# A change to a kernel

A Trainium2 kernel in raw Bass. Each change is traced through the code before it is run; then its result is given, and at the end why.

## The inputs

The reference program's inputs, by name, type and shape:

~~~text
x: float32 [8, 256, 128]
ctx_1024: float32 [8, 256, 128]
mask_BxS_ik0: int32 [8, 256]
mask_Bx1x1xS2_ff0: float32 [8, 1, 1, 256]
L0_ffn_W1: float32 [512, 128]
L0_ffn_b1: float32 [512]
L0_ffn_W2: float32 [128, 512]
L0_ffn_b2: float32 [128]
L1_xattn_Wq: float32 [128, 1024]
L1_xattn_Wkv: float32 [128, 2048]
L1_xattn_Wout: float32 [1024, 128]
L1_xattn_bout: float32 [128]
L1_ffn_bn_gamma: float32 [128]
L1_ffn_bn_beta: float32 [128]
L1_ffn_w_q: float32 [2048, 128]
L1_ffn_keys_p: float32 [8, 32, 2, 128]
L1_ffn_down: float32 [8192, 128]
L1_ffn_up: float32 [8192, 128]
L2_xattn_Wq: float32 [128, 128]
L2_xattn_bq: float32 [128]
L2_xattn_Wk: float32 [128, 128]
L2_xattn_bk: float32 [128]
L2_xattn_Wv: float32 [128, 128]
L2_xattn_bv: float32 [128]
L2_xattn_Wo: float32 [128, 128]
L2_xattn_bo: float32 [128]
L2_ffn_w_red: float32 [128, 16]
L2_ffn_wg: float32 [8, 16]
L2_ffn_W1: float32 [8, 128, 256]
L2_ffn_b1: float32 [8, 256]
L2_ffn_W2: float32 [8, 256, 128]
L2_ffn_b2: float32 [8, 128]
L3_xattn_Wq: float32 [128, 1024]
L3_xattn_Wk: float32 [128, 1024]
L3_xattn_Wv: float32 [128, 1024]
L3_xattn_Wo: float32 [1024, 128]
L3_ffn_gate_w: float32 [8, 128]
L3_ffn_we_gate: float32 [8, 128, 128]
L3_ffn_we_up: float32 [8, 128, 128]
L3_ffn_we_down: float32 [8, 128, 128]
L3_ffn_ws_gate: float32 [256, 128]
L3_ffn_ws_up: float32 [256, 128]
L3_ffn_ws_down: float32 [128, 256]
~~~

## The kernel

This version passes the check below. Parts that the changes do not touch are left out, as marked.

~~~python
from contextlib import ExitStack
import concourse.bass as bass
from concourse import mybir
from concourse.alu_op_type import AluOpType as ALU
ACT = mybir.ActivationFunctionType
AX = mybir.AxisListType.X
F32 = mybir.dt.float32
BF16 = mybir.dt.bfloat16
I32 = mybir.dt.int32
U32 = mybir.dt.uint32
P = 128
D = 128
BATCH, SEQ = 8, 256
TOKENS = BATCH * SEQ
TILES = TOKENS // P
# ... lines 16 to 20 left out
GROUP = 512
GROUPS = TOKENS // GROUP
TPG = GROUP // P
# ... lines 24 to 31 left out
    layer.ctx, layer.xn, layer.ln, layer.stat, layer.stages = c["ctx"], c["xn"], c["ln"], c["stat"], c["stages"]
class Wide:
    def __init__(self, kind, base, number):
        self.kind, self.wide, self.number = kind, True, number
# ... lines 36 to 38 left out
        self.after = dict(base, ctx=base["ctx"] + BATCH, xn=base["xn"] + TPB * BATCH, ln=base["ln"] + BATCH,
                          stat=base["stat"] + 7 * BATCH, stages=base["stages"] + 1)
class Narrow:
    def __init__(self, kind, base, number):
        self.kind, self.wide, self.number = kind, False, number
        take_counts(self, base)
        self.after = dict(base, ctx=base["ctx"] + (BATCH if kind == "raw" else 0), xn=base["xn"] + TPB * BATCH, ln=base["ln"] + BATCH,
                          stat=base["stat"] + 7 * BATCH, stages=base["stages"] + 1)
    def g(self, b):
        return BATCH * self.number + b
# ... lines 49 to 52 left out
def build(nc, w, out, layers):
    with ExitStack() as ctx:
        def sb(name, shape, dt=F32):
            return ctx.enter_context(nc.sbuf_tensor("sb_" + name, shape, dt))
        def sem(name):
            return ctx.enter_context(nc.semaphore(name))
        x = sb("x", [P, TILES, D])
        xn_all = sb("xn_all", [P, TILES, D])
        xnT_all = sb("xnT_all", [P, TOKENS])
        ident = sb("ident", [P, P])
# ... lines 63 to 73 left out
        scratch = sb("scratch", [P, 8])
# ... lines 75 to 78 left out
        xn = sb("xn", [P, TPB, D])
# ... lines 80 to 83 left out
        both = sb("both", [P, 4096])
# ... lines 85 to 122 left out
        psum = ctx.enter_context(nc.psum_tensor("bank", [P, 8 * GROUP], F32))
        bank = [psum[:, i * GROUP:(i + 1) * GROUP] for i in range(8)]
# ... lines 125 to 140 left out
        xn_ready = sem("xn_ready")
# ... lines 142 to 144 left out
        n_s, n_max, n_t, n_qa, n_st = sem("n_s"), sem("n_max"), sem("n_t"), sem("n_qa"), sem("n_st")
# ... lines 146 to 179 left out
        S = dict(
# ... lines 181 to 187 left out
        plan, now = [], zero
        for kind in kinds[:layers]:
# ... lines 190 to 197 left out
        for A in plan:
# ... lines 199 to 203 left out
        ffn = feed_forward(nc, ctx, sb, sem, S, w)
# ... lines 205 to 209 left out
        def _(sp):
# ... lines 211 to 227 left out
            for A in layers_attn:
                more = A is not layers_attn[-1]
                if A.kind == "keys":
                    sp.wait_ge(ffn.lnT_done, 3 * GROUPS)
# ... lines 232 to 245 left out
                if A is layers_attn[0]:
                    for kind, pairs in layer_weights:
                        if kind.startswith("ffn"):
                            ffn.loads(sp, kind)
                        for dst, name in pairs:
                            src = w["bq2" if name == "bq2row" else name]
                            if name in ("bo1", "bo2", "bq2row"):
                                src = src.rearrange("p o -> o p").broadcast_to([P, D])
                            sp.dma_start(dst[:], src).then_inc(w_in[layer_of[kind]], 16)
            for kind, pairs in layer_weights:
                sp.wait_ge(w_in[layer_of[kind]], 16 * (len(pairs) or ffn.n_loads(kind)))
            sp.wait_ge(w_in[1], 16 * ffn.n_loads("ffn0"))
# ... lines 258 to 260 left out
            if plan[-1].kind == "ffn3":
                for g in range(GROUPS):
                    sp.wait_ge(ffn.added[3], g + 2)
                    tiles = slice(TPG * g, TPG * g + TPG)
                    sp.dma_start(out[:, tiles, :], x[:, tiles, :]).then_inc(out_done, 16)
                sp.wait_ge(out_done, 16 * GROUPS)
            else:
                sp.wait_ge(stage_done, len(plan))
# ... lines 269 to 274 left out
            return bass.AP(tensor=flat.tensor, offset=flat.offset, ap=[list(flat.ap[0]), [32, 4], [D + 8, 4], [1, 8]])
        AHEAD = (1, 2, 3, 6)
        def narrow_steps():
# ... lines 278 to 284 stand in the diff
                pe.wait_ge(xn_ready, A.xn + TPB * m + TPB)
                if m > 0:
                    pe.wait_ge(n_copied, 3 * A.g(m - 1) + 3)
                for i in range(TPB):
                    last = pe.transpose(bank[2][:, i * P:(i + 1) * P], xn[:, i, :], ident[:])
                back = m - 3
                if biased_kind and back >= 0:
                    pe.wait_ge(n_fin, 2 * A.g(back) + 2)
                    for i in range(TPB):
                        last = pe.transpose(bank[2][:, SEQ + i * P:SEQ + (i + 1) * P],
                                            heads_all[:, TPB * back + i, :], ident[:])
# ... lines 296 to 441 left out
            for b in narrow_steps():
# ... lines 443 to 474 left out
                        pe.wait_ge(n_ot, 2 * A.g(b) + 1)
                        out_product(m - 3, bank[0])
# ... lines 477 to 486 stand in the diff
                if biased_kind:
                    if m >= 1:
# ... lines 489 to 492 left out
                    act.activation(XO[:, 0:width], bank[2][:, 0:width], ACT.Copy).then_inc(n_xnT, 1)
                else:
                    if m >= 2:
                        act.wait_ge(n_s, 3 * A.g(m - 2) + 3)
                    act.activation(QTN[:, m % 2, :], bank[2][:, 0:SEQ], ACT.Copy).then_inc(n_xnT, 1)
            def ahead_of_all():
# ... lines 499 to 503 left out
                for n, home in enumerate(AHEAD):
                    act.wait_ge(pre_done, 4 + n + 1)
                    act.activation(values_all[:, TPG * n:TPG * n + TPG, :],
                                   bank[home][:].rearrange("p (t d) -> p t d", t=TPG), ACT.Copy).then_inc(pre_out, 1)
# ... lines 508 to 512 left out
            def copy_half(n, k):
                at = 3 * A.g(n) + k
                act.wait_ge(n_s, at + 1)
                if 3 * n + k >= 2:
                    act.wait_ge(n_max, at - 1)
                act.activation(halves[:, at % 2, :], psum[:, 2 * GROUP:4 * GROUP], ACT.Copy).then_inc(n_copied, 1)
            def queries_out(b):
                for half_ in range(2):
# ... lines 521 to 523 left out
                    act.activation(QA[:, 2 * half_:2 * half_ + 2, :],
                                   bank[4 + half_][:].rearrange("p (s n) -> p s n", s=2), ACT.Copy).then_inc(n_qa, 1)
# ... lines 526 to 531 left out
            def heads_out(b, half_):
# ... lines 533 to 535 left out
                act.activation(OTN[:, half_ * GROUP:(half_ + 1) * GROUP], bank[half_][:], ACT.Copy).then_inc(n_ot, 1)
            def turned_heads(back, home):
                act.wait_ge(n_ln, A.lns(BATCH + back - (BATCH - 3)))
                act.wait_ge(n_out, back)
                act.activation(XO[:, SEQ:2 * SEQ], home[:, SEQ:2 * SEQ], ACT.Copy).then_inc(n_xnT, 1)
# ... lines 541 to 550 left out
            for b in narrow_steps():
# ... lines 552 to 568 left out
                if biased_kind and m < BATCH:
                    queries(m)
                if b == 3 and not biased_kind:
# ... lines 572 to 577 stand in the diff
                dve.wait_ge(newton_step, LN_CHAIN * (A.ln + m + 1))
                if m >= 1:
                    dve.wait_ge(n_ln, A.lns(m - 1))
                    if not biased_kind:
                        dve.wait_ge(n_xa, A.g(m - 1) + 1)
                for i in range(TPB):
                    dve.tensor_scalar(xn[:, i, :], x[:, TPB * m + i, :], mv[:, i, 0:1], rstd[:, i:i + 1],
                                      ALU.subtract, ALU.mult).then_inc(xn_ready, 1)
# ... lines 586 to 607 left out
            def maxima(n, k):
# ... lines 609 to 612 left out
                reduce_half(n, k, 0, psum[:, 0:2 * GROUP]).then_inc(n_half, 1)
                dve.wait_ge(n_copied, at + 1)
                reduce_half(n, k, 2, halves[:, at % 2, :]).then_inc(n_max, 1)
            def reduce_half(n, k, r, src):
                i = 1 if k < 2 else 0
                flat = XA[:, n % 2, i].rearrange("p s d -> p (s d)")
                if k < 2:
                    first, dims = 2 * k * D + (0 if k else 16) + 32 * r, [[32, 2], [D, 2]]
                    src = src.rearrange("p (r s n) -> p r s n", r=2, s=2)
                else:
                    first, dims = 16 + 32 * r, [[32, 2], [2 * D - 16, 2], [D, 2]]
                    src = src.rearrange("p (r h s n) -> p r h s n", r=2, h=2, s=2)
                to = bass.AP(tensor=flat.tensor, offset=flat.offset + first, ap=[list(flat.ap[0])] + dims)
                return dve.tensor_reduce(to, src, AX, ALU.max, negate=True)
            def finish(b, half_):
                g = 2 * A.g(b) + half_
                dve.wait_ge(n_back, g + 1)
                src = bank[6 + half_][:].rearrange("p (s i r c) -> p s i r c", s=2, i=TPB, r=4)
# ... lines 631 to 690 left out
        def narrow_pool(pool, A):
            biased_kind = A.kind == "bias"
            def key_forms(m):
# ... lines 694 to 699 left out
                src = keys_all[:, m * SEQ:(m + 1) * SEQ] if biased_kind else ctxT[:]
# ... lines 701 to 734 left out
            def bias_residual(m):
                pool.wait_ge(xn_ready, A.xn + TPB * m + TPB)
# ... lines 737 to 773 left out
        def wide_parts(eng, step):
            for u in range(STEPS):
                step("first", 0, u)
# ... lines 777 to 779 left out
            for u in range(STEPS):
                step("last", BATCH - 1, u)
        def steps_back(b, u, n):
# ... lines 783 to 789 stand in the diff
            def heads(b, u):
                return A.pairs // 2 + STEPS * b + u
            def norm(b):
                pe.wait_ge(xn_ready, A.xn + TPB * b + TPB)
                if not known_below(b, 1):
                    pe.wait_ge(w_v_out, A.values + 4 * b)
                for i in range(TPB):
                    last = pe.transpose(bank[6][:, i * P:(i + 1) * P], xn[:, i, :], ident[:])
# ... lines 798 to 911 left out
            weighted(last_b, 2)
            transposes(last_b, 6)
# ... lines 914 to 920 stand in the diff
                return A.pairs // 2 + STEPS * b + u
            def queries_keys(b, j):
                act.wait_ge(w_qk, pair(b, j) + 1)
                act.activation(QK[:, j, :, :], bank[7][:].rearrange("p (a n) -> p a n", a=2), ACT.Copy)\
# ... lines 925 to 935 left out
            def copy_pt(b, t):
# ... lines 937 to 940 left out
                act.activation(PTW[:, t % 2, :, :, P:2 * P], bank[5][:].rearrange("p (h i q) -> p h i q", h=2, i=TPB),
                               ACT.Copy).then_inc(w_pt[1], 1)
# ... lines 943 to 967 left out
            last_b = BATCH - 1
            heads_out(last_b, 2)
# ... lines 970 to 975 stand in the diff
            def penalty(b):
                if A.kind == "rows":
# ... lines 978 to 980 left out
            def normalise(b):
                dve.wait_ge(newton_step, LN_CHAIN * (A.ln + b + 1))
                for i in range(TPB):
                    dve.tensor_scalar(xn[:, i, :], x[:, TPB * b + i, :], mv[:, i, 0:1], rstd[:, i:i + 1],
                                      ALU.subtract, ALU.mult).then_inc(xn_ready, 1)
# ... lines 986 to 993 left out
            def values(b, v):
# ... lines 995 to 998 left out
                dve.tensor_copy(VW[:, kt, half_ * GROUP:(half_ + 1) * GROUP], bank[6][:]).then_inc(w_v_out, 1)
# ... lines 1000 to 1006 left out
            def maxima(b, t):
# ... lines 1008 to 1015 left out
                dve.memset(scratch[:, 1:2], 0.0).then_inc(w_turn, 1)
# ... lines 1017 to 1092 left out
        def wide_pool(pool, A):
            def step(part, b, u):
# ... lines 1095 to 1102 left out
                if u == 1 and A.kind == "rows":
                    pool.wait_ge(xn_ready, A.xn + TPB * b + TPB)
                    xb = x[:, bass.ds(TPB * b, TPB), :]
                    pool.tensor_tensor(xb, xb, bo1[:].unsqueeze(1).broadcast_to([P, TPB, D]), ALU.add)\
                        .then_inc(biased, 1)
            if A.kind == "rows":
                pool.wait_ge(w_in[layer_of[A.kind]], 16 * WIDE_LOADS[A.kind])
# ... lines 1110 to 1129 stand in the diff
            base = A.stat + 7 * b
            for i in range(TPB):
                dve.bn_stats(batch_stats[:, i, :], x[:, TPB * b + i, :]).then_inc(stat_step, 1)
# ... lines 1133 to 1199 left out
        self.kind = kind
        take_counts(self, base)
        self.index = int(kind[3:])
        norms = 3 if kind == "ffn1" else 2
        self.after = dict(base, xn=base["xn"] + TILES, ln=base["ln"] + norms,
                          stat=base["stat"] + EARLY + 2 * TPB + 6 + (GROUPS + 4 if norms == 3 else 0),
                          stages=base["stages"] + 1)
# ... lines 1207 to 1209 left out
PK_HEADS, NK, TOPK = 8, 32, 8
BANDS = ((0, 1, 8, 0), (1, 2, 4, 8), (2, 4, 2, 12), (4, 8, 1, 16))
CANDIDATES = 20
EXPERTS = 8
CAPACITY = 640
def feed_forward(nc, ctx, sb, sem, S, w):
    x, xn_all, xnT_all, ident, identB = (S[n] for n in ("x", "xn_all", "xnT_all", "ident", "identB"))
    bank, outT, QT, OT, both, KM, VP = (S[n] for n in ("bank", "outT", "QT", "OT", "both", "KM", "VP"))
    stats, mv, veps, vbits, rstd = (S[n] for n in ("stats", "mv", "veps", "vbits", "rstd"))
    onesB, w_in, const_in, psum = S["onesB"], S["w_in"], S["const_in"], S["psum"]
    stat_step, seed_ready, newton_step, xn_ready = (S[n] for n in ("stat_step", "seed_ready", "newton_step", "xn_ready"))
    stage_done, setup_done, scratch, early_step = (S[n] for n in ("stage_done", "setup_done", "scratch", "early_step"))
    W1T, W2T = sb("W1T", [P, 512]), sb("W2T", [P, 512])
    b1c, b2c = sb("b1c", [P, 4]), sb("b2c", [P, 1])
# ... lines 1224 to 1227 left out
    WKQ, keysT = sb("WKQ", [P, 16, P]), sb("keysT", [P, 512])
    AK = QT[:, 0:2, :].rearrange("p a b -> p (a b)")
    downT, up = sb("downT", [P, NE_USED]), sb("up", [P, CHUNKS, D])
    gamma, beta = sb("gamma", [P, 1]), sb("beta", [P, 1])
# ... lines 1232 to 1242 left out
    f1b = sb("f1b", [P, 16])
# ... lines 1244 to 1248 left out
    gateW = sb("gateW", [P, 2, EXPERTS])
    WG, WU, WD = (sb(n, [P, EXPERTS, P]) for n in ("WG", "WU", "WD"))
    SG, SU, SD = (sb(n, [P, 2, P]) for n in ("SG", "SU", "SD"))
    sel = sb("sel", [P, EXPERTS, P], BF16)
    iota8 = sb("iota8", [P, EXPERTS])
    before = sb("before", [P, P], BF16)
# ... lines 1255 to 1269 left out
    tern_step = sem("tern_step")
    lnT_done, xnT_ready = sem("lnT_done"), sem("xnT_ready")
    up_done = [sem(f"up_done{i}") for i in range(4)]
# ... lines 1273 to 1275 left out
    back_done = [sem(f"back_done{i}") for i in range(4)]
    added = [sem(f"added{i}") for i in range(4)]
    ak_done, ak_ready = sem("ak_done"), sem("ak_ready")
    bn_step, bn_ready = sem("bn_step"), sem("bn_ready")
    xb_ready, sim_done, sims_ready = sem("xb_ready"), sem("sim_done"), sem("sims_ready")
# ... lines 1281 to 1287 left out
    lg_done = sem("lg_done")
# ... lines 1289 to 1296 left out
    down_done = [sem("down_done2"), sem("down_done3")]
# ... lines 1298 to 1301 left out
    F = Programs()
    F.lnT_done, F.added, F.WKQ, F.sums = lnT_done, added, WKQ, mixed
# ... lines 1304 to 1315 left out
    def weights_in(eng, A):
        eng.wait_ge(w_in[layer_no[A.kind]], 16 * len(lists[A.kind]))
# ... lines 1318 to 1328 left out
    def early_moments(dve, A):
        dve.wait_ge(early_step, EARLY * (A.index + 1))
# ... lines 1331 to 1334 left out
    def normalise(dve, lo, hi):
        for i in range(lo, hi):
            dve.tensor_scalar(xn_all[:, i, :], x[:, i, :], mv[:, i, 0:1], rstd[:, i:i + 1],
                              ALU.subtract, ALU.mult).then_inc(xn_ready, 1)
    def early_norms(dve, A):
        dve.wait_ge(newton_step, LN_CHAIN * (A.ln + 1))
        normalise(dve, 0, EARLY)
    def norm_vector(dve, A):
        tile_stats(dve, EARLY, TILES, A.stat + EARLY + 3)
# ... lines 1344 to 1359 stand in the diff
        for i in range(TPG):
            last = pe.transpose(home[:, i * P:(i + 1) * P], outT[:, i * P:(i + 1) * P], ident[:])
        last.then_inc(back_done[A.index], 1)
    def add_vector(dve, A, g, home):
        dve.wait_ge(back_done[A.index], g + 1)
        if A.index == 3:
            dve.wait_ge(sh_added, g + 1)
        xg = x[:, bass.ds(TPG * g, TPG), :]
        dve.tensor_tensor(xg, home[:].rearrange("p (i d) -> p i d", i=TPG), xg, ALU.add).then_inc(added[A.index], 1)
    def known_zero(g):
        return isinstance(g, int) and g == 0
# ... lines 1371 to 1374 left out
    def with_adds(dve, A, home, body, before_last):
        dve.nop().then_inc(added[A.index], 1)
        groups(dve, body)
        before_last()
        add_vector(dve, A, GROUPS - 1, home)
# ... lines 1380 to 1383 left out
    def abs_sums(act):
        act.wait_ge(w_in[1], 16 * len(lists["ffn0"]))
        act.activation(absjunk, W1T[:], ACT.Abs, accum_out=abssum[:, 0:1]).then_inc(abs_ready, 1)
# ... lines 1387 to 1398 stand in the diff
                          start=True, stop=True).then_inc(up_done[0], 1)
            if not known_zero(g):
                back_tensor(pe, A, g - 1, bank[5])
            if known_zero(g):
                pe.wait_ge(tern_step, 8)
# ... lines 1404 to 1410 left out
        back_tensor(pe, A, GROUPS - 1, bank[5])
    def scalar0(act, A):
        weights_in(act, A)
        norm_scalar(act, A)
        def body(g):
            for s in range(4):
                act.wait_ge(up_done[0], 4 * g + s + 1)
                if not known_zero(g):
                    act.wait_ge(out_ready, g)
                act.activation(hidden[:, s, :], bank[s][:], ACT.Gelu, bias=b1c[:, s:s + 1]).then_inc(act_ready[0], 1)
            if not known_zero(g):
                act.wait_ge(back_done[0], g)
            act.wait_ge(out_ready, g + 1)
            act.activation(outT[:], bank[4][:], ACT.Identity, bias=b2c[:]).then_inc(outT_ready[0], 1)
        groups(act, body)
    def ternary(dve):
# ... lines 1427 to 1434 left out
        for n, wt in enumerate((W1T, W2T)):
            dve.tensor_scalar(below, wt[:], neghalf[:, n:n + 1], None, ALU.is_lt).then_inc(tern_step, 1)
            dve.wait_ge(tern_step, 4 * n + 1)
            dve.scalar_tensor_tensor(out=above, in0=wt[:], scalar=half[:, n:n + 1], in1=below,
                                     op0=ALU.is_gt, op1=ALU.subtract).then_inc(tern_step, 1)
            dve.wait_ge(tern_step, 4 * n + 2)
            dve.tensor_tensor(below, above, wt[:], ALU.subtract).then_inc(tern_step, 1)
            dve.wait_ge(tern_step, 4 * n + 3)
            dve.tensor_tensor(wt[:], wt[:], below, ALU.add).then_inc(tern_step, 1)
            dve.wait_ge(tern_step, 4 * n + 4)
    def vector0(dve, A, before_last):
        norm_vector(dve, A)
        def body(g):
            if not known_zero(g):
                add_vector(dve, A, g - 1, bank[5])
        with_adds(dve, A, bank[5], body, before_last)
    def steps1(eng, step):
        far = TILES
        for t in range(TPG):
            step(t, far, t, t)
        with eng.Fori(1, GROUPS - 1) as g:
            for t in range(TPG):
                step(far, far, TPG * g + t, t)
        for t in range(TPG):
            step(far, TPG - 1 - t, TILES - TPG + t, t)
    def weight_bank(c):
# ... lines 1461 to 1477 stand in the diff
        def lower(i, half_):
            for c in range(4):
                last = pe.matmul(bank[6 + half_][:, c * P:(c + 1) * P],
                                 downT[:, (4 * half_ + c) * P:(4 * half_ + c + 1) * P],
                                 xnT_all[:, bass.ds(i * P, P)], start=True, stop=True)
            last.then_inc(up_done[1], 1)
        def upper(i, t):
# ... lines 1485 to 1488 left out
            last.then_inc(back_done[1], 1)
        def step(first, last_, i, t):
            for h in range(PK_HEADS):
                pe.wait_ge(gated_ready, PK_HEADS * i + h + 1)
                if h == 0 and first > 0:
                    pe.wait_ge(mixed, 2 * i)
                for c in range(CHUNKS):
                    last = pe.matmul(weight_bank(c), gated[:, h % 4, c * P:(c + 1) * P], ident[:],
                                     is_transpose=True, start=(h == 0 and c % 4 == 0),
                                     stop=(h == PK_HEADS - 1 and c % 4 == 3), skip_group_check=True)
                last.then_inc(wT_done, 1)
                if h == 0:
                    pe.wait_ge(act_ready[1], 2 * i + 2)
                    if last_ > 1:
                        similar(i + 2, t)
                    if first > 0:
                        upper(i - 1, t - 1)
                if h == 1 and last_ > 0:
                    if last_ > 1:
                        pe.wait_ge(sims_ready, i + 3)
                    lower(i + 1, 0)
                if h == 2 and last_ > 0:
                    if first > 0:
                        pe.wait_ge(added[1], i)
                    lower(i + 1, 1)
# ... lines 1514 to 1519 stand in the diff
        similar(1, 1)
        steps1(pe, step)
        prepare_tensor(pe)
        pe.wait_ge(added[1], TILES - 1)
        upper(TILES - 1, TPG - 1)
# ... lines 1525 to 1536 stand in the diff
            act.activation(xbT[:, t % 2, :], xnT_all[:, bass.ds(i * P, P)], ACT.Identity, bias=bn_c[:], scale=bn_a[:])\
               .then_inc(xb_ready, 1)
        def copy_sims(first, i, t):
            act.wait_ge(sim_done, i + 1)
            if first > 3:
                act.wait_ge(top_done, 16 * (i - 3))
                act.wait_ge(gated_ready, PK_HEADS * (i - 3))
            act.activation(sims[:, t % 4, :], bank[6][:], ACT.Copy).then_inc(sims_ready, 1)
        def lowered(first, i, t):
            for half_ in range(2):
                act.wait_ge(up_done[1], 2 * i + half_ + 1)
                if half_ == 0 and first > 1:
                    act.wait_ge(back_done[1], i - 1)
                act.activation(HG[:, t % 2, 4 * half_:4 * half_ + 4, :],
                               bank[6 + half_][:].rearrange("p (c n) -> p c n", c=4), ACT.Gelu).then_inc(act_ready[1], 1)
        def step(first, last_, i, t):
            for h in range(PK_HEADS):
                n = PK_HEADS * i + h
                act.wait_ge(sum_ready, n + 1)
# ... lines 1556 to 1561 stand in the diff
                    copy_sims(first + 2, i + 2, t + 2)
                if h == 6 and last_ > 0:
                    lowered(first + 1, i + 1, t + 1)
        lowered(0, 0, 0)
        act.activation(scratch[:, 3:4], gamma[:], ACT.Sigmoid)
        act.wait_ge(bn_ready, 1)
        inputs(0, 0, 0)
# ... lines 1569 to 1575 stand in the diff
            pool.wait_ge(sims_ready, i + 1)
            if first > 0:
                pool.wait_ge(combos_done, len(BANDS) * (i + 1))
            s = sims[:, t % 4, :].rearrange("p (h q k) -> p h q k", h=PK_HEADS, q=2)
            for h in range(PK_HEADS):
                if first == 0 and h == 1:
                    pool.wait_ge(combos_done, len(BANDS))
                if first > 0 or h >= 4:
                    pool.wait_ge(gated_ready, PK_HEADS * i + h - 3)
                dst = pairsum[:, h % 4, :].rearrange("p (i j) -> p i j", i=NK)
                pool.tensor_tensor(dst, s[:, h, 0, :].unsqueeze(2).broadcast_to([P, NK, NK]),
                                   s[:, h, 1, :].unsqueeze(1).broadcast_to([P, NK, NK]), ALU.add)\
                    .then_inc(sum_ready, 1)
        steps1(pool, step)
    def vector1(dve, A, before_last):
        norm_vector(dve, A)
        for g in range(GROUPS):
            dve.wait_ge(xnT_ready, GROUPS * A.index + g + 1)
            dve.bn_stats(bnstats[:, g, :], xnT_all[:, g * GROUP:(g + 1) * GROUP]).then_inc(stat_step, 1)
        at = A.stat + EARLY + 2 * TPB + 6
        dve.wait_ge(stat_step, at + GROUPS)
        dve.bn_aggr(bnmv[:], bnstats[:].rearrange("p g s -> p (g s)")).then_inc(stat_step, 1)
        dve.wait_ge(stat_step, at + GROUPS + 1)
# ... lines 1599 to 1602 left out
        dve.tensor_tensor(bn_a[:], rstd[:, 0:1], gamma[:], ALU.mult).then_inc(bn_step, 1)
# ... lines 1604 to 1608 left out
        def tops(i, t, lo, hi):
            if lo == 0:
                dve.wait_ge(sims_ready, i + 1)
                S["own_wait"](dve)
            for n in range(lo, hi):
                dve.max(top[:, t % 2, n, :], sims[:, t % 4, n * NK:(n + 1) * NK]).then_inc(top_done, 1)
# ... lines 1615 to 1676 left out
    def up3(pe, g, n):
        if known_zero(g) and n < 2:
            pe.wait_ge(sh_act, 2 * GROUPS - 1 + n)
        else:
            pe.wait_ge(prod_step, EXPERTS * g + n - 1)
        pe.matmul(bank[2 * (n % 2)][:], WG[:, n, :], xnT_all[:, bass.ts(g, GROUP)], start=True, stop=True)
        pe.matmul(bank[2 * (n % 2) + 1][:], WU[:, n, :], xnT_all[:, bass.ts(g, GROUP)],
                  start=True, stop=True).then_inc(up_done[3], 1)
# ... lines 1685 to 1701 left out
    def shared_act(act, q):
# ... lines 1703 to 1707 left out
        act.activation(shared_u[:, q % 4, :], bank[2 * u + 1][:], ACT.Copy).then_inc(sh_act, 1)
    def shared_evac(act, g):
        act.wait_ge(sh_down, g + 1)
        act.activation(shared_out[:, g, :], bank[4 + g % 2][:], ACT.Copy).then_inc(sh_out, 1)
    def pool3(pool, A):
# ... lines 1713 to 1718 left out
        def add(g):
            pool.wait_ge(sh_out, g + 1)
            xg = x[:, TPG * g:TPG * g + TPG, :]
            pool.tensor_tensor(xg, xg, shared_out[:, g, :].rearrange("p (i d) -> p i d", i=TPG), ALU.add)\
                .then_inc(sh_added, 1)
        for q in range(2 * GROUPS):
            product(q)
            if q >= 5 and q % 2 == 1:
# ... lines 1727 to 1740 stand in the diff
        width = TILES * EXPERTS
        pe.matmul(bank[7][:, 0:width], before[:], flat, start=True, stop=True)
        for n in range(1, TILES):
            last = pe.matmul(bank[7][:, n * EXPERTS:width], onesB[:], flat[:, 0:width - n * EXPERTS],
                             start=False, stop=True, skip_group_check=True)
        last.then_inc(count_done, 1)
    def gate_turn(pe, A, first):
        pe.wait_ge(parts_ready, A.index - 1)
        for i in range(TILES):
            home = bank[first + i // 8][:].bitcast(BF16)
            last = pe.transpose(home[:, (i % 8) * P:(i % 8 + 1) * P], parts[:, i, :], identB[:])
            if i % 8 == 7:
                last.then_inc(gT_done, 1)
    def gate_exp(act, A):
        act.wait_ge(gexp_go, A.index - 1)
# ... lines 1756 to 1762 left out
    def gate_vector(dve, A):
# ... lines 1764 to 1773 left out
        dve.wait_ge(lg_done, k + 1)
# ... lines 1775 to 1821 left out
    def prepare_tensor(pe):
        pe.wait_ge(w_in[5], 16 * len(lists["ffn2"]))
        pe.wait_ge(gate_w_step, 7)
        pe.transpose(bank[0][0:16, 0:8], wgn[:], ident[0:8, 0:8]).then_inc(gate_w_step, 1)
# ... lines 1826 to 1828 left out
    def prepare_scalar(act):
        act.wait_ge(gate_w_step, 2)
        act.activation(wnorm[:, 1:2], wnorm[:, 0:1], ACT.Sqrt).then_inc(gate_w_step, 1)
    def prepare_squares(dve):
        dve.wait_ge(w_in[5], 16 * len(lists["ffn2"]))
# ... lines 1834 to 1854 left out
        dve.tensor_copy(wgnT[:], bank[0][0:16, 0:8]).then_inc(gate_w_step, 1)
    def prepare_gate_vector(dve):
        dve.wait_ge(gate_w_step, 10)
# ... lines 1858 to 1865 stand in the diff
                gate_turn(pe, A, 4)
        pe.wait_ge(gT_ready, 2)
        pe.wait_ge(b2_step, 6)
        def down(g, n):
            pe.wait_ge(gated_done[0], 16 * g + n + 1)
            pe.matmul(bank[6][:], F2[:, n, :], gated_ring[:, n % 4, :], start=False, stop=(n == 15))\
              .then_inc(down_done[0], 1)
        def body(g):
            for n in range(16):
                if n % 2 == 0:
                    if not (known_zero(g) and n < 4):
# ... lines 1877 to 1892 left out
    def scalar2(act, A):
        weights_in(act, A)
        norm_scalar(act, A)
        def body(g):
            for n in range(16):
                act.wait_ge(up_done[2], 16 * g + n + 1)
# ... lines 1899 to 1903 left out
                act.activation(to, bank[n % 4][:], ACT.Gelu, bias=f1b[:, n:n + 1]).then_inc(act_ready[2], 1)
# ... lines 1905 to 1908 left out
            act.wait_ge(down_done[0], 16 * g + 16)
            if not known_zero(g):
                act.wait_ge(back_done[2], g)
            act.activation(outT[:], bank[6][:], ACT.Copy).then_inc(outT_ready[2], 1)
        groups(act, body)
    def vector2(dve, A, before_last):
# ... lines 1915 to 1917 left out
        def body(g):
            for n in range(16):
# ... lines 1920 to 1922 left out
                if not (known_zero(g) and n < 4):
                    dve.wait_ge(down_done[0], 16 * g + n - 3)
                acts = first_acts[n] if known_zero(g) else act_ring[:, n % 4, :]
                dve.tensor_tensor(gated_ring[:, n % 4, :], bank[4 + n // 2 % 2][:], acts, ALU.mult)\
                   .then_inc(gated_done[0], 1)
                if n == 2 and not known_zero(g):
                    add_vector(dve, A, g - 1, bank[7])
# ... lines 1930 to 1937 stand in the diff
        shared_down(pe, 0)
        shared_up(pe, 4)
# ... lines 1940 to 1947 left out
        pe.wait_ge(sh_out, GROUPS - 1)
        def down(g, n):
            pe.wait_ge(gated_done[1], EXPERTS * g + n + 1)
            pe.matmul(bank[6][:], WD[:, n, :], gated_ring[:, n % 4, :], start=(n == 0), stop=(n == EXPERTS - 1))\
              .then_inc(down_done[1], 1)
        def body(g):
            for n in range(EXPERTS):
                if known_zero(g) and n == 1:
                    pe.wait_ge(sh_out, GROUPS)
                if not (known_zero(g) and n < 2):
                    pe.wait_ge(gated_done[1], EXPERTS * g + n - 1)
# ... lines 1959 to 1970 stand in the diff
        norm_scalar(act, A)
        shared_act(act, 0)
# ... lines 1973 to 1985 left out
        def body(g):
            for n in range(EXPERTS):
                act.wait_ge(up_done[3], EXPERTS * g + n + 1)
                if known_zero(g) and n < 4:
                    act.wait_ge(sh_prod, n + 5)
# ... lines 1991 to 2001 stand in the diff
        gate_vector(dve, A)
        def body(g):
            for n in range(EXPERTS):
                dve.wait_ge(act_ready[3], EXPERTS * g + n + 1)
                if known_zero(g) and n < 4:
                    dve.wait_ge(sh_prod, n + 5)
                    dve.wait_ge(sh_down, 3 + n // 2)
                else:
                    dve.wait_ge(down_done[1], EXPERTS * g + n - 3)
                up_bank = bank[2 * (n % 2) + 1]
                dve.tensor_tensor(shared_u[:, n % 4, :], up_bank[:], act_ring[:, n % 4, :], ALU.mult)\
                   .then_inc(prod_step, 1)
                dve.wait_ge(prod_step, EXPERTS * g + n + 1)
# ... lines 2015 to 2034 stand in the diff
        {"ffn0": vector0, "ffn1": vector1, "ffn2": vector2, "ffn3": vector3}[A.kind](dve, A, before_last)
        dve.wait_ge(added[A.index], TILES if A.kind == "ffn1" else GROUPS + 1)
        dve.nop().then_inc(stage_done, 1)
    def pool(pool_, A, rsqrt, clear_next):
        if A.kind in ("ffn1", "ffn3"):
            rsqrt(pool_, 0, EARLY, A.ln)
        pool_.wait_ge(xn_ready, A.xn + TILES)
        clear_next()
        if A.kind == "ffn1":
# ... lines 2044 to 2049 stand in the diff
    F.loads, F.setup_vector, F.tensor, F.scalar, F.vector, F.pool = loads, setup_vector, tensor, scalar, vector, pool
    return F
def kernel(**inputs):
# ... lines 2053 to 2065 left out
def lay_out(np, ml_dtypes, **i):
# ... lines 2067 to 2079 left out
    a = dict(
# ... lines 2081 to 2085 left out
        ident=np.eye(P, dtype=np.float32), identB=np.eye(P, dtype=np.float32).astype(bf),
        triB=c(np.stack([tri, tri], 1).astype(bf)),
        headmask=c((np.arange(P)[:, None] // 8 == np.arange(HEADS)[None, :]).astype(np.float32)),
        W1T=c(i["L0_ffn_W1"].T), b1c=col(i["L0_ffn_b1"], 4), b2c=col(i["L0_ffn_b2"]),
# ... lines 2090 to 2092 left out
        gamma=col(i["L1_ffn_bn_gamma"]), beta=col(i["L1_ffn_bn_beta"]),
        WKQ=c(i["L1_ffn_w_q"].reshape(16, P, D).transpose(1, 0, 2)),
        keysT=c(i["L1_ffn_keys_p"].transpose(3, 0, 2, 1).reshape(P, 512)),
# ... lines 2096 to 2103 left out
        before=(np.arange(P)[:, None] < np.arange(P)[None, :]).astype(bf),
# ... lines 2105 to 2108 left out
        SG=c(i["L3_ffn_ws_gate"].T.reshape(P, 2, P)), SU=c(i["L3_ffn_ws_up"].T.reshape(P, 2, P)),
        SD=c(i["L3_ffn_ws_down"].T.reshape(2, P, D).transpose(1, 0, 2)),
    )
    return a, (P, TILES, D)
~~~

## The check

Each version is built for the chip and then run in the instruction-level simulator with its race detector on. The run must end, and the outputs must be finite and agree with the reference within bounds. A version can fail by a data race, a semaphore race, a deadlock, NaN or inf, wrong values, a read of memory that it has not written, or a refusal by the build. The simulator fills memory that was never written with NaN and refuses most reads of bytes that still belong to an earlier tile.

## Change 1, to the kernel above

~~~diff
--- before.py
+++ after.py
@@ -278,7 +278,7 @@
             return range(-1, BATCH)
         def score_banks(first):
             return psum[:, first * GROUP:(first + 4) * GROUP].rearrange("p (r n) -> p r n", r=4)
-        def narrow_tensor(pe, A):
+        def narrow_tensor(pe, A, following):
             WQ, WK, WV, WO = weights.get(A.kind, (None,) * 4)
             biased_kind = A.kind == "bias"
             def turn_norm(m):
@@ -477,10 +477,12 @@
                 if m == BATCH and biased_kind:
                     pe.wait_ge(n_ot, 2 * A.g(b) + 1)
                     last_products(m - 3, bank[0])
+            if following:
+                ffn.early_turns(pe, following)
             if biased_kind:
                 turn_heads(BATCH - 1, bank[3])
                 last_products(BATCH - 1, bank[3])
-        def narrow_scalar(act, A):
+        def narrow_scalar(act, A, following):
             biased_kind = A.kind == "bias"
             def norm_out(m):
                 act.wait_ge(n_ln, A.lns(m))
@@ -572,6 +574,10 @@
                     ffn.abs_sums(act)
             if biased_kind:
                 turned_heads(BATCH - 1, bank[3])
+            if following:
+                act.wait_ge(n_max, 3 * A.g(BATCH - 1) + 3)
+                ffn.early_copies(act, following)
+                ffn.tables_ahead(act, following)
         def narrow_vector(dve, A, following):
             biased_kind = A.kind == "bias"
             def normalise(m):
@@ -783,7 +789,7 @@
             return (b, u - n) if u >= n else (b - 1, u - n + STEPS)
         def wide_scores(t):
             return psum[:, (t % 2) * 2 * GROUP:(t % 2 + 1) * 2 * GROUP].rearrange("p (h i k) -> p h i k", h=2, i=TPB)
-        def wide_tensor(pe, A):
+        def wide_tensor(pe, A, following):
             WQ, WK, WV, WO = weights[A.kind]
             def pair(b, t):
                 return A.pairs + PAIRS * b + t
@@ -914,7 +920,9 @@
             transposes(last_b, 7)
             weighted(last_b, 3)
             out_product(last_b, PAIRS * BATCH)
-        def wide_scalar(act, A):
+            if following:
+                ffn.early_turns(pe, following)
+        def wide_scalar(act, A, following):
             def pair(b, t):
                 return A.pairs + PAIRS * b + t
             def heads(b, u):
@@ -970,6 +978,9 @@
             copy_pt(last_b, 6)
             copy_pt(last_b, 7)
             heads_out(last_b, 3)
+            if following:
+                ffn.tables_ahead(act, following)
+                ffn.early_copies(act, following)
         def wide_vector(dve, A, following):
             def pair(b, t):
                 return A.pairs + PAIRS * b + t
@@ -1110,20 +1121,20 @@
             wide_parts(pool, step)
         @block.tensor
         def _(pe):
-            for A in plan:
+            for A, following in zip(plan, plan[1:] + [None]):
                 if isinstance(A, Wide):
-                    wide_tensor(pe, A)
+                    wide_tensor(pe, A, following)
                 elif isinstance(A, Narrow):
-                    narrow_tensor(pe, A)
+                    narrow_tensor(pe, A, following)
                 else:
                     ffn.tensor(pe, A)
         @block.scalar
         def _(act):
-            for A in plan:
+            for A, following in zip(plan, plan[1:] + [None]):
                 if isinstance(A, Wide):
-                    wide_scalar(act, A)
+                    wide_scalar(act, A, following)
                 elif isinstance(A, Narrow):
-                    narrow_scalar(act, A)
+                    narrow_scalar(act, A, following)
                 else:
                     ffn.scalar(act, A)
         def norm_stats(dve, A, b):
@@ -1344,16 +1355,27 @@
         S["root"](dve, EARLY, TILES, A.ln + 1)
         dve.wait_ge(newton_step, LN_CHAIN * (A.ln + 2))
         normalise(dve, EARLY, TILES)
+    def norm_home(A, g):
+        return bank[3 if g == GROUPS - 1 else (4, 5, 0)[g] if A.kind in ("ffn0", "ffn2") else g]
+    def turn_group(pe, A, g):
+        pe.wait_ge(xn_ready, A.xn + TPG * (g + 1))
+        home = norm_home(A, g)
+        for i in range(TPG):
+            last = pe.transpose(home[:, i * P:(i + 1) * P], xn_all[:, TPG * g + i, :], ident[:])
+        last.then_inc(lnT_done, 1)
+    def copy_group(act, A, g):
+        act.wait_ge(lnT_done, GROUPS * A.index + g + 1)
+        act.activation(xnT_all[:, g * GROUP:(g + 1) * GROUP], norm_home(A, g)[:], ACT.Copy).then_inc(xnT_ready, 1)
+    def early_turns(pe, A):
+        for g in range(GROUPS - 1):
+            turn_group(pe, A, g)
+    def early_copies(act, A):
+        for g in range(GROUPS - 1):
+            copy_group(act, A, g)
     def norm_tensor(pe, A):
-        for g in range(GROUPS):
-            pe.wait_ge(xn_ready, A.xn + TPG * (g + 1))
-            for i in range(TPG):
-                last = pe.transpose(bank[g][:, i * P:(i + 1) * P], xn_all[:, TPG * g + i, :], ident[:])
-            last.then_inc(lnT_done, 1)
+        turn_group(pe, A, GROUPS - 1)
     def norm_scalar(act, A):
-        for g in range(GROUPS):
-            act.wait_ge(lnT_done, GROUPS * A.index + g + 1)
-            act.activation(xnT_all[:, g * GROUP:(g + 1) * GROUP], bank[g][:], ACT.Copy).then_inc(xnT_ready, 1)
+        copy_group(act, A, GROUPS - 1)
     def back_tensor(pe, A, g, home):
         pe.wait_ge(outT_ready[A.index], g + 1)
         pe.wait_ge(added[A.index], g + 1)
@@ -1387,12 +1409,18 @@
         act.wait_ge(abs_ready, 1)
         act.activation(absjunk, W2T[:], ACT.Abs, accum_out=abssum[:, 1:2]).then_inc(abs_ready, 1)
     def tensor0(pe, A):
+        pe.wait_ge(tern_step, 4)
+        pe.wait_ge(xnT_ready, GROUPS - 1)
+        for s in range(3):
+            pe.matmul(bank[s][:], W1T[:, s * P:(s + 1) * P], xnT_all[:, 0:GROUP],
+                      start=True, stop=True).then_inc(up_done[0], 1)
         norm_tensor(pe, A)
-        pe.wait_ge(tern_step, 4)
         def body(g):
             if known_zero(g):
                 pe.wait_ge(xnT_ready, GROUPS * A.index + GROUPS)
             for s in range(4):
+                if known_zero(g) and s < 3:
+                    continue
                 if not known_zero(g):
                     pe.wait_ge(act_ready[0], 4 * g - 4 + s + 1)
                 pe.matmul(bank[s][:], W1T[:, s * P:(s + 1) * P], xnT_all[:, bass.ts(g, GROUP)],
@@ -1461,17 +1489,17 @@
         return bank[4 + c // 4][:, (c % 4) * P:(c % 4 + 1) * P]
     def sig_bank(h):
         return psum[:, (h % 2) * 2 * GROUP:(h % 2 + 1) * 2 * GROUP]
-    def key_products(pe, A):
-        weights_in(pe, A)
-        for p in range(2):
-            for h in range(PK_HEADS):
-                c = (2 * h + p) * NK
-                last = pe.matmul(bank[4][:, c:c + NK], WKQ[:, p * PK_HEADS + h, :], keysT[:, c:c + NK],
-                                 start=True, stop=True)
+    def key_products(pe, p):
+        for h in range(PK_HEADS):
+            c = (2 * h + p) * NK
+            last = pe.matmul(bank[4][:, c:c + NK], WKQ[:, p * PK_HEADS + h, :], keysT[:, c:c + NK],
+                             start=True, stop=True)
         last.then_inc(ak_done, 1)
     def tensor1(pe, A):
+        weights_in(pe, A)
+        key_products(pe, 0)
         norm_tensor(pe, A)
-        pe.wait_ge(ak_ready, 1)
+        key_products(pe, 1)
         def similar(i, t):
             pe.wait_ge(xb_ready, i + 1)
             pe.matmul(bank[6][:], xbT[:, t % 2, :], AK, start=True, stop=True).then_inc(sim_done, 1)
@@ -1514,6 +1542,7 @@
         pe.wait_ge(xnT_ready, GROUPS * A.index + 1)
         lower(0, 0)
         lower(0, 1)
+        pe.wait_ge(ak_ready, 1)
         pe.wait_ge(act_ready[1], 1)
         similar(0, 0)
         pe.wait_ge(sims_ready, 1)
@@ -1525,12 +1554,15 @@
         prepare_tensor_end(pe)
     def tables_ahead(act, A):
         weights_in(act, A)
-        prepare_scalar(act)
-        act.activation(scratch[:, 5:6], gamma[:], ACT.Gelu)
+        if A.kind == "ffn1":
+            prepare_scalar(act)
+        src, kind = {"ffn0": (b2c[:], ACT.Gelu), "ffn1": (gamma[:], ACT.Gelu), "ffn2": (f1b[:, 0:1], ACT.Gelu),
+                     "ffn3": (SG[:, 0, 0:1], ACT.Silu)}[A.kind]
+        act.activation(scratch[:, 5:6], src, kind)
     def scalar1(act, A):
-        act.wait_ge(ak_done, 1)
+        norm_scalar(act, A)
+        act.wait_ge(ak_done, 2)
         act.activation(AK, bank[4][:], ACT.Copy).then_inc(ak_ready, 1)
-        norm_scalar(act, A)
         def inputs(first, i, t):
             if first > 1:
                 act.wait_ge(sim_done, i - 1)
@@ -1556,6 +1588,8 @@
                 if first > 0 or h >= 2:
                     act.wait_ge(gated_ready, n - 1)
                 act.activation(sig_bank(h), pairsum[:, h % 4, :], ACT.Sigmoid).then_inc(sig_ready, 1)
+                if first == 0 and h == 0:
+                    copy_sims(1, 1, 1)
                 if h == 1 and last_ > 2:
                     inputs(first + 3, i + 3, t + 3)
                 if h == 4 and last_ > 1:
@@ -1569,7 +1603,6 @@
         inputs(1, 1, 1)
         copy_sims(0, 0, 0)
         inputs(2, 2, 2)
-        copy_sims(1, 1, 1)
         steps1(act, step)
     def pool1(pool, A):
         def step(first, last_, i, t):
@@ -1727,14 +1760,15 @@
                 add((q - 5) // 2)
         add(GROUPS - 2)
         add(GROUPS - 1)
-    def gate_logits(pe, A):
+    def gate_logits(pe, A, groups_):
         k = A.index - 2
-        for i in range(TILES):
-            if i % TPG == 0:
-                pe.wait_ge(xnT_ready, GROUPS * A.index + i // TPG + 1)
-            last = pe.matmul(bank[6][:, i * EXPERTS:(i + 1) * EXPERTS], xnT_all[:, i * P:(i + 1) * P], gateW[:, k, :],
-                             start=True, stop=True)
-        last.then_inc(lg_done, 1)
+        for g in groups_:
+            pe.wait_ge(xnT_ready, GROUPS * A.index + g + 1)
+            for i in range(TPG * g, TPG * g + TPG):
+                last = pe.matmul(bank[6][:, i * EXPERTS:(i + 1) * EXPERTS], xnT_all[:, i * P:(i + 1) * P],
+                                 gateW[:, k, :], start=True, stop=True)
+        if g == GROUPS - 1:
+            last.then_inc(lg_done, 1)
     def gate_counts(pe):
         pe.wait_ge(count_done, 1)
         flat = picks[:].rearrange("p t e -> p (t e)")
@@ -1858,8 +1892,9 @@
         dve.tensor_copy(gateW[:, 0, :], bank[4][:, 0:8]).then_inc(gate_w_step, 1)
     def tensor2(pe, A):
         weights_in(pe, A)
+        gate_logits(pe, A, range(GROUPS - 1))
         norm_tensor(pe, A)
-        gate_logits(pe, A)
+        gate_logits(pe, A, (GROUPS - 1,))
         for n in range(16):
             up2(pe, 0, n)
             if n == GATE_AFTER2:
@@ -1930,8 +1965,9 @@
         with_adds(dve, A, bank[7], body, before_last)
     def tensor3(pe, A):
         weights_in(pe, A)
+        gate_logits(pe, A, range(GROUPS - 1))
         norm_tensor(pe, A)
-        gate_logits(pe, A)
+        gate_logits(pe, A, (GROUPS - 1,))
         for q in range(4):
             shared_up(pe, q)
         gate_counts(pe)
@@ -1959,12 +1995,14 @@
                 pe.matmul(bank[4 + n % 2][:], sel[:, n, :], gT[:, bass.ts(g, GROUP)],
                           start=True, stop=True).then_inc(bc_done[1], 1)
                 up3(pe, g, n)
+                if n == 0 and not known_zero(g):
+                    down(g - 1, EXPERTS - 1)
                 if n == 1 and not known_zero(g):
                     back_tensor(pe, A, g - 1, bank[7])
                 if n >= 1:
                     down(g, n - 1)
-            down(g, EXPERTS - 1)
         groups(pe, body)
+        down(GROUPS - 1, EXPERTS - 1)
         back_tensor(pe, A, GROUPS - 1, bank[7])
     def scalar3(act, A):
         weights_in(act, A)
@@ -1991,11 +2029,14 @@
                 else:
                     act.wait_ge(prod_step, EXPERTS * g + n - 3)
                 act.activation(act_ring[:, n % 4, :], bank[2 * (n % 2)][:], ACT.Silu).then_inc(act_ready[3], 1)
-            act.wait_ge(down_done[1], EXPERTS * g + EXPERTS)
-            if not known_zero(g):
-                act.wait_ge(back_done[3], g)
+                if n == 0 and not known_zero(g):
+                    out_copy(g)
+        def out_copy(g):
+            act.wait_ge(down_done[1], EXPERTS * g)
+            act.wait_ge(added[3], g)
             act.activation(outT[:], bank[6][:], ACT.Copy).then_inc(outT_ready[3], 1)
         groups(act, body)
+        out_copy(GROUPS)
     def vector3(dve, A, before_last):
         weights_in(dve, A)
         norm_vector(dve, A)
@@ -2015,20 +2056,16 @@
                 dve.wait_ge(bc_done[1], EXPERTS * g + n + 1)
                 dve.tensor_tensor(gated_ring[:, n % 4, :], bank[4 + n % 2][:], shared_u[:, n % 4, :],
                                   ALU.mult).then_inc(gated_done[1], 1)
-                if n == 1 and not known_zero(g):
+                if n == 2 and not known_zero(g):
                     add_vector(dve, A, g - 1, bank[7])
         with_adds(dve, A, bank[7], body, before_last)
     def setup_vector(dve):
         dve.memset(onesB[:], 1.0).then_inc(setup_done, 1)
         dve.memset(onesF[:], 1.0).then_inc(setup_done, 1)
     def tensor(pe, A):
-        if A.kind == "ffn1":
-            key_products(pe, A)
         pe.wait_ge(stage_done, A.stages)
         {"ffn0": tensor0, "ffn1": tensor1, "ffn2": tensor2, "ffn3": tensor3}[A.kind](pe, A)
     def scalar(act, A):
-        if A.kind == "ffn1":
-            tables_ahead(act, A)
         act.wait_ge(stage_done, A.stages)
         {"ffn0": scalar0, "ffn1": scalar1, "ffn2": scalar2, "ffn3": scalar3}[A.kind](act, A)
     def vector(dve, A, before_last):
@@ -2044,6 +2081,7 @@
             pool1(pool_, A)
         if A.kind == "ffn3":
             pool3(pool_, A)
+    F.early_turns, F.early_copies, F.tables_ahead = early_turns, early_copies, tables_ahead
     F.early_tiles, F.early_moments, F.early_norms = early_tiles, early_moments, early_norms
     F.prepare_squares, F.ternary, F.abs_sums, F.abs_total = prepare_squares, ternary, abs_sums, abs_total
     F.n_loads = lambda kind: len(lists[kind])
~~~

### Trace

1. Hunks in order.
- narrow_tensor/narrow_scalar take `following`; PE gains `early_turns` before `turn_heads(BATCH - 1, bank[3])`; ACT gains an `n_max` wait, `early_copies`, `tables_ahead`.
- wide_tensor/wide_scalar gain the same at their ends, tables first and without the `n_max` wait.
- Block loops zip `plan` with its successor.
- `norm_home`, `turn_group`, `copy_group`: banks 4,5,0,3 (ffn0, ffn2) or 0,1,2,3; xn_all, xnT_all, lnT_done, xnT_ready.
- tensor0: three up products in banks 0..2 before group 3.
- key_products split by p; ak_done reaches 2; the ak_ready wait moves.
- tables_ahead: every ffn kind; scratch column 5.
- `copy_sims(1, 1, 1)` moves into ACT step 0.
- gate_logits split by groups, bank 6.
- tensor3/scalar3/vector3: last down product and out copy move into the next trip, the add from n == 1 to n == 2.
- key_products and tables_ahead calls are removed from `tensor` and `scalar`; exports added.

2. Is the early part exactly three groups? A.stat advances by `EARLY + 2 * TPB + 6`, and `norm_vector` starts at `A.stat + EARLY + 3`. Its second part spans two steps for each of the TILES - EARLY tiles plus three steps, giving TILES - EARLY = TPB = 2 and EARLY = 14. Early groups 0, 1, 2 wait for xn_ready at A.xn+4, +8, +12, so they need none of batch 7's tiles. PE waiting before batch 7's product does not by itself make a cycle. The call site of `early_norms` is left out, so its place beside DVE's last waits stays unseen.

3. Which banks can an early turn hit? `bo1` belongs to "rows" (pool adds it), `lnT_done, 3 * GROUPS` puts "keys" after ffn2; ffn1 and ffn3 therefore follow wide kinds by the bias and wait numbering, ffn0 and ffn2 narrow ones. Narrow biased: the product for batch m-3 = 5 at m = 8 is in bank 0, and group 2 also goes to bank 0. Group 2 waits for xn_ready +12, and those tiles include batch 5, whose DVE add must precede its moments. That orders the read before the turn. Batch 7 uses bank 3, outside 4, 5, 0. Banks 4 and 5 were last read by `exps`, and PE has waited for its last `n_exp` count. Wide: banks 0..2 held scores, and PE has consumed the PT copies made from their exponentials before `out_product(last_b, ...)`.

4. xnT_all written during attention: is anything else living there? Aliases are in left-out lines. halves has two slots of 1024 floats, the size of xnT_all, and DVE reads it until the last maximum. ACT waits `n_max >= 3 * A.g(7) + 3`, which is exactly the last `reduce_half(n, k, 2, ...)`. If it is the alias, it is guarded. In the wide case the copy waits for lnT_done, after all of PE's attention work.

5. Counts. lnT_done and xnT_ready are still four per ffn: three early, one in `norm_tensor`. copy_group waits GROUPS*index+g+1; for ffn2 g=0 that is 9, g=3 is 12. SP's wait for 12 before "keys" still means all of ffn2's turns.

6. tensor0. `xnT_ready >= 3` covers ACT's copy out of bank 0 (group 2), so up products in banks 0..2 do not meet a reader. W1T is final at tern_step 4, waited for. Bank 3: group 3 is turned, xnT_ready 4 is waited for, then s=3 is written. up_done[0] goes 1,2,3 then 4; ACT's `4 * g + s + 1` matches.

7. ffn1 keys. p=0 and p=1 write disjoint columns of bank 4, each with start=True; the Trainium skill's PSUM page says such a start clears bits, not data, and nothing accumulates here. ak_done 1, then 2; ACT waits 2. PE waits ak_ready before `similar(0, 0)`, the first reader of AK, and before step transposes into bank 4. Both products now follow stage_done. Closed.

8. tables_ahead. weights_in guards b2c, gamma, f1b and SG. The writes of scratch column 5 are all on ACT, with covering waits between them. For ffn1, prepare_scalar still runs before the stage wait, as its DVE partner expects.

9. `copy_sims(1, 1, 1)`. Bank 6 runs: similar(0), copy 0, similar(1), copy 1, similar(2). What orders copy 1 before similar(2)? `similar` waits only `xb_ready >= 3`, and inputs(2) is issued before copy 1. In PE step 0, h=0 it also waits gated_ready 1 and act_ready[1] 2. act_ready comes from lowered(0), earlier. Formerly sigmoid 0 followed copy 1 on ACT, so gated_ready 1 implied copy 1. Now copy 1 is issued after sigmoid 0, and that path is gone. The wait `sims_ready, i + 3` at h=1 is too late for similar(2).

10. The other path is DVE: `tops(1, ...)` starts with `sims_ready, 2`. If DVE begins it before gated product 0, gated_ready 1 again implies copy 1. That body is left out. Pool at step 1 wants combos_done 8 before any sum of tile 1 and runs about three heads ahead of gating, so tops of tile 1 must begin early in step 0; whether before or after the first gating is not printed. In time, copy 1 (512 columns) sits directly behind sigmoid 0, whereas similar(2) waits for a 1024-column DVE product and eight transposes. No cycle arises: sigmoid 0 needs sum_ready 1 only, which needs sims_ready 1. This is an open ordering.

11. First trips of steps1: first is 0,1,2,3, so the moved copy is issued once. sims_ready stays 1, 2, then 3 from `copy_sims(first + 2, ...)` at h=4.

12. gate_logits: groups 0..2 wait 9,10,11 (ffn2), the last call waits 12 and g=3 sends lg_done once. Bank 6 is idle after stage_done. Before `up2` touches banks 0..3, xnT_ready 12 has been met.

13. ffn3, g=1. n=0: gated_done 7, up3 with prod_step 7, then down(0,7) waits gated_done 8. ACT after Silu 8 waits down_done 8 and added[3] 1 (the nop), copies bank 6. PE n=1: back_tensor waits outT_ready 1, added 1, so down(1,0) with start=True follows ACT's read. DVE adds at n=2 after back_done 1; n=2 needs down_done 7. No cycle.
g=3: out_copy waits down_done 24 and added 3, so back(1) has read outT. Tail: down(3,7), out_copy(4) waits 32 and added 4, back_tensor(3), add. added ends at 5 = GROUPS+1.

14. Weighing. Counts, banks and ring slots close in every printed place. The riskiest new access is `similar(2)` into bank 6 beside the moved copy 1; no printed line closes it outright, only a probable DVE `sims_ready` wait in `tops(1)` ahead of the first gated product. If that wait falls later, the fault is an unordered bank 6 write against an ACT read. The need for early tops of tile 1 makes the ordering slightly more likely than not, so a pass is forecast with a race as the main alternative.

Verdict before the run: it passes the check (chance of passing: 56 in 100).

### Result

The version failed with a data race.

~~~text
PsumBankConflict: PSUM bank conflict (core 0): PE WRITE(bank) and the earlier Activation READ(bank) both use PSUM bank 6, partitions 0-31, and nothing orders them: the earlier instruction is Activation instruction #516 and engine PE is only synchronized with Activation instructions through #515.
Prior Instruction I-7029 : ACT Activation wait:S[sim_done]>=2 out=[dt.float32@sb_OT_set+512:[[2048, 128], [1, 512]]] in=[dt.float32@bank_set+3072:[[4096, 128], [1, 512]], 0, 1, 0] func=ActivationFunctionType.Copy  update:S[sims_ready]++1
Current Instruction I-2288 :  PE Matmult wait:S[xb_ready]>=3 out=[dt.float32@bank_set+3072:[[4096, 128], [1, 512]]] in=[dt.float32@sb_QT_set:[[2048, 128], [1, 512]], dt.float32@sb_QT_set+512:[[2048, 128], [1, 128]]] start_tensor_calc=True stop_tensor_calc=True tile_size=(128, 128) tile_position=(0, 0)  update:S[sim_done]++1
~~~

## Trying a fix

Step 9 found it: the message pairs PE's `similar(2)` (`xb_ready` >= 3) with Activation #516, copy 1 of bank 6. PE knows only #515. A repair can make PE wait for `sims_ready` 2 before that write, keeping the moved copy.

~~~diff
--- before.py
+++ after.py
@@ -1529,4 +1529,6 @@
                     pe.wait_ge(act_ready[1], 2 * i + 2)
                     if last_ > 1:
+                        if first == 0:
+                            pe.wait_ge(sims_ready, 2)
                         similar(i + 2, t)
                     if first > 0:
~~~

With `sims_ready` at 2, copy 1 has read bank 6 before `similar(2)` writes it. In later steps `act_ready[1]` already covers the preceding copy. No cycle is added: copy 1 needs only sigmoid 0 and `sim_done` 2, both independent of this PE wait. The remaining risk is a second fault in ffn2 or ffn3, whose early turns rest partly on left-out lines; the printed counts there close, so a pass is the likelier end. Chance of passing: 80 in 100.

The patched version passed the check.

The run confirms that PE's wait for `sims_ready` 2 cures the race and brings no deadlock; the patched version was not run on a chip. The guard `first == 0` adds order in step 0 alone and keeps the moved copy. The first matmul of tile 2 can no longer overlap copy 1, which is the order needed. Issuing `copy_sims(1, 1, 1)` before sigmoid 0 again would restore the old cover, but take back that hunk.

## Why change 1 failed

The rule is in the PSUM page of the Trainium skill: accesses of two engines to one bank and quadrant must be ordered. Before the change the copy preceded sigmoid 0 on ACT's strict FIFO queue, so PE's wait for `gated_ready` 1 covered it.

A chip is exposed too: the page says an overlapping PE write and ScalarE read raises `PSUM_COLLISION` and mostly gives wrong data, and a late copy would read tile 2's values. Whether they overlap in time is not run.

The trace in hindsight. Step 9 found the exact pair and the lost order: "Now copy 1 is issued after sigmoid 0, and that path is gone." Step 10 then hoped for another path, through DVE's `sims_ready` wait in `tops(1, ...)` ahead of the first gated product, and added a timing argument. Step 14 called that order "slightly more likely than not" and turned it into a pass.

The timing argument cannot close a race: a sigmoid followed by a short copy is not an order. The DVE argument rested on Pool needing `combos_done` 8 for tile 1, which says nothing about gated product 0. Step 10's "must begin early in step 0" does not follow either: Pool waits for `combos_done` 8 only after its tile 0 sums, the last of which already waits for `gated_ready` 4. The sigmoid feeding that product needs only tile 0: Pool gives `sum_ready` 1 on `sims_ready` 1 alone. Where DVE places `tops(1, ...)` is not printed, and the message shows that no such path covered the copy.

The finding of step 9 deserved a forecast of failure by a data race. The counts in step 13 hold on recounting.

To carry over. When a PSUM evacuation is moved later on its engine, list every wait before the next write to that bank and check that one of them implies the moved instruction itself; an argument from durations closes nothing.
